# A change to a kernel

A Trainium2 kernel in Tile. Each change is traced through the code before it is run; then its result is given, and at the end why.

## The inputs

From the reference program:

~~~python
kernel_name = 'mk_seq_preln_d4_jaxref_r8_3be235'
~~~

The reference program's inputs, by name, type and shape:

~~~text
L0_attn_x: float32 [2, 1024, 128]
L0_attn_ln_g: float32 [128]
L0_attn_ln_b: float32 [128]
L0_attn_W_in: float32 [128, 512]
L0_attn_conv_w: float32 [256, 4]
L0_attn_conv_b: float32 [256]
L0_attn_W_xp: float32 [256, 40]
L0_attn_W_dt: float32 [8, 256]
L0_attn_b_dt: float32 [256]
L0_attn_A_log: float32 [256, 16]
L0_attn_D_param: float32 [256]
L0_attn_W_out: float32 [256, 128]
L0_attn_res_scale: float32 [1]
L0_ffn_wg: float32 [32, 128]
L0_ffn_w1: float32 [32, 128, 128]
L0_ffn_w2: float32 [32, 128, 128]
L0_ffn_w3: float32 [32, 128, 128]
L0_ffn_sw1: float32 [128, 128]
L0_ffn_sw2: float32 [128, 128]
L0_ffn_sw3: float32 [128, 128]
L1_attn_wq: float32 [128, 128]
L1_attn_w_down: float32 [128, 64]
L1_attn_wk_up: float32 [64, 128]
L1_attn_wv_up: float32 [64, 128]
L1_attn_wo: float32 [128, 128]
L1_ffn_router_w: float32 [128, 8]
L1_ffn_router_b: float32 [8]
L1_ffn_w1: float32 [8, 128, 512]
L1_ffn_b1: float32 [8, 512]
L1_ffn_w2: float32 [8, 512, 128]
L1_ffn_b2: float32 [8, 128]
L1_ffn_ow1: float32 [128, 512]
L1_ffn_ob1: float32 [512]
L1_ffn_ow2: float32 [512, 128]
L1_ffn_ob2: float32 [128]
L2_attn_Wq: float32 [128, 128]
L2_attn_Wk: float32 [128, 128]
L2_attn_Wv: float32 [128, 128]
L2_attn_Wo: float32 [128, 128]
L2_ffn_weight: float32 [128, 128]
L2_ffn_alpha: float32 [1]
L2_ffn_bias: float32 [128]
L3_attn_qkv_w: float32 [128, 384]
L3_attn_qkv_b: float32 [384]
L3_attn_qn_scale: float32 [8]
L3_attn_qn_bias: float32 [8]
L3_attn_kn_scale: float32 [8]
L3_attn_kn_bias: float32 [8]
L3_attn_ttt_gate: float32 [128, 512]
L3_attn_ttt_val: float32 [128, 512]
L3_attn_ttt_proj: float32 [512, 128]
L3_attn_proj_w: float32 [128, 128]
L3_attn_proj_b: float32 [128]
L3_ffn_router_w: float32 [7, 128]
L3_ffn_w_gate: float32 [7, 128, 512]
L3_ffn_w_up: float32 [7, 128, 512]
L3_ffn_w_down: float32 [7, 512, 128]
L3_ffn_sw_gate: float32 [1, 128, 512]
L3_ffn_sw_up: float32 [1, 128, 512]
L3_ffn_sw_down: float32 [1, 512, 128]
~~~

## The kernel

This version passes the check below. Parts that the changes do not touch are left out, as marked.

~~~python
from contextlib import ExitStack
import numpy as np
import concourse.bass as bass
import concourse.tile as tile
from concourse import mybir
from concourse.ap import dram_disjoint_views
F32 = mybir.dt.float32
BF16 = mybir.dt.bfloat16
I32 = mybir.dt.int32
AF = mybir.ActivationFunctionType
ALU = mybir.AluOpType
AX = mybir.AxisListType
PSUM = bass.MemoryType.PSUM
DRAM = bass.MemoryType.DRAM
P = 128
N = 2048
NT = N // P
D = 128
B = 2
L = 1024
TPB = L // P
CH = 512
NCHUNK = N // CH
# ... lines 24 to 38 left out
def _constants():
# ... lines 40 to 52 left out
    inv = 1.0 / 10000.0 ** (np.arange(0, 8, 2, dtype=np.float32) / 8)
# ... lines 54 to 61 left out
class Net:
# ... lines 63 to 65 left out
    def pool(self, ctx, name, bufs=1, **kw):
        return ctx.enter_context(self.tc.tile_pool(name=name, bufs=bufs, **kw))
    def psum(self, ctx, name, bufs=1):
        return self.pool(ctx, name, bufs, space=PSUM)
    def evac(self, out, in_):
        self.turn ^= 1
        if self.turn:
            self.nc.vector.tensor_copy(out, in_)
        else:
            self.nc.scalar.copy(out, in_)
    def mm(self, out, lhsT, rhs, start=True, stop=True):
        self.nc.tensor.matmul(out, lhsT, rhs, start=start, stop=stop)
    def tr(self, out, in_):
        n = in_.shape[0]
        self.nc.tensor.transpose(out, in_, self.ident[:n, :n])
# ... lines 81 to 101 left out
    def transpose_tokens(self, src, dst, ps, tag="tp"):
        for g in range(NT // 4):
            t = ps.tile([P, CH], F32, tag=tag, name=tag)
            for j in range(4):
                self.tr(t[:, j * P : (j + 1) * P], src[:, 4 * g + j, :])
            self.evac(dst[:, g * CH : (g + 1) * CH], t)
# ... lines 108 to 164 left out
    def setup(self):
# ... lines 166 to 173 left out
        at = 0
# ... lines 175 to 179 left out
        self.ones = c.tile([P, P], F32, tag="ones", name="ones")
# ... lines 181 to 199 left out
    def big(self):
        return self.wbig.tile([P, 12288], F32, tag="wbig", name="wbig")
    def mamba(self):
        nc, a, tc, x = self.nc, self.a, self.tc, self.x
        E2 = 2
        NS = 16
        with ExitStack() as ctx:
# ... lines 207 to 218 left out
            for n, name in enumerate(("conv_b", "b_dt", "D_param")):
                nc.sync.dma_start(vecs[:, n, :], a["L0_attn_" + name].rearrange("(h p) -> p h", p=P))
            ln = keep.tile([P, 2], F32, tag="ln", name="ln")
            for n, name in enumerate(("ln_g", "ln_b")):
                nc.sync.dma_start(ln[:, n : n + 1], a["L0_attn_" + name].unsqueeze(1))
            res = self.row(keep, a["L0_attn_res_scale"], 1, "res")
            am = keep.tile([P, E2, NS], F32, tag="am", name="am")
            nc.sync.dma_start(am, a["L0_attn_A_log"].rearrange("(h p) n -> p h n", p=P))
            nc.scalar.activation(am, am, AF.Exp)
            nc.vector.tensor_scalar_mul(am, am, -1.0)
# ... lines 229 to 233 left out
            for at in (32, 64):
                nc.vector.tensor_copy(
                    pick[at : at + NS], self.ident[at : at + NS, at : at + NS].unsqueeze(2).to_broadcast([NS, NS, P])
                )
            u2 = keep.tile([P, E2, N], F32, tag="u2", name="u2")
            zs = keep.tile([P, E2, N], F32, tag="zs", name="zs")
            dt = keep.tile([P, E2, N], F32, tag="dt", name="dt")
            dtu = keep.tile([P, E2, N], F32, tag="dtu", name="dtu")
            xd = keep.tile([96, N], F32, tag="xd", name="xd")
            with ExitStack() as ctx2:
                pa = self.pool(ctx2, "m_a", side="right")
                ps = self.psum(ctx2, "m_ps", bufs=4)
                xnT = pa.tile([P, N], F32, tag="xnT", name="xnT")
                with ExitStack() as ctx3:
                    pl = self.pool(ctx3, "m_l", side="right")
                    h1 = pl.tile([P, NT, D], F32, tag="h1", name="h1")
                    h2 = pl.tile([P, NT, D], F32, tag="h2", name="h2")
                    self.layernorm(x, h1, pl, "l1")
                    self.layernorm(h1, h2, pl, "l2")
# ... lines 253 to 255 left out
                    for g in range(NCHUNK):
                        t = ps.tile([P, CH], F32, tag="a", name="tp")
                        for j in range(4):
                            self.tr(t[:, j * P : (j + 1) * P], h2[:, 4 * g + j, :])
# ... lines 260 to 264 left out
                for hf in range(E2):
                    up = pc.tile([P, B, L + 3], F32, tag="up", name="up")
                    nc.gpsimd.memset(up[:, :, 0:3], 0.0)
                    for g in range(NCHUNK):
# ... lines 269 to 271 left out
                        self.evac(up[:, g // 2, o : o + CH], t)
                    cv = pc.tile([P, B, L], F32, tag="cv", name="cv")
# ... lines 274 to 280 left out
                    nc.scalar.activation(
                        u2[:, hf, :].rearrange("p (b l) -> p b l", b=B), cv, AF.Silu
                    )
                    for g in range(NCHUNK):
# ... lines 285 to 287 left out
                for g in range(NCHUNK):
# ... lines 289 to 292 left out
                    self.evac(xd[:, s], t[:96, :])
                    for hf in range(E2):
                        t = ps.tile([P, CH], F32, tag="a", name="dt")
                        self.mm(t, w_dt[:, hf * P : (hf + 1) * P], xd[0:8, s])
                        bias = vecs[:, 1, hf : hf + 1]
# ... lines 298 to 301 left out
                        nc.scalar.activation(r, t, AF.Relu, bias=bias)
                        nc.scalar.activation(e, t, AF.Abs, bias=bias)
                        nc.scalar.activation(e, e, AF.Exp, scale=-1.0)
# ... lines 305 to 310 left out
            with ExitStack() as ctx2:
                sc = self.pool(ctx2, "m_sc", bufs=2, side="right")
                ps_y = self.psum(ctx2, "m_y")
                ps_b = self.psum(ctx2, "m_b", bufs=2)
                for b in range(B):
                    tok = slice(b * L, (b + 1) * L)
                    y = [ps_y.tile([P, L], F32, tag=f"y{hf}", name=f"y{hf}") for hf in range(E2)]
                    for n in range(NS):
                        bc = []
                        for at in (32, 64):
# ... lines 321 to 327 left out
                            bc.append(t)
                        for hf in range(E2):
                            dA = sc.tile([P, L], F32, tag="dA", name="dA")
                            dBu = sc.tile([P, L], F32, tag="dBu", name="dBu")
                            h = sc.tile([P, L], F32, tag="h", name="h")
                            nc.scalar.activation(dA, dt[:, hf, tok], AF.Exp, scale=am[:, hf, n : n + 1])
# ... lines 334 to 336 left out
                            for g in range(2):
                                s = slice(g * CH, (g + 1) * CH)
                                self.mm(y[hf][:, s], self.ident, h[:, s], start=n == 0, stop=n == NS - 1)
                    for hf in range(E2):
                        yt = sc.tile([P, L], F32, tag="dA", name="yt")
# ... lines 342 to 354 left out
    def load_moe0(self):
        nc, a = self.nc, self.a
        t = self.big()
        v = t.rearrange("p (k e h) -> p k e h", k=3, e=32)
        for s in range(0, 32, 8):
            for k, name in enumerate(("w1", "w3", "w2")):
# ... lines 361 to 368 left out
    def moe0(self, wts):
        nc, a, x = self.nc, self.a, self.x
        E, CAP, K = 32, 320, 4
        w1, w3, w2 = wts[:, 0], wts[:, 1], wts[:, 2]
        with ExitStack() as ctx:
            po = self.pool(ctx, "e_one")
            sw = po.tile([P, 3, P], F32, tag="sw", name="sw")
            for k, name in enumerate(("sw1", "sw3", "sw2")):
# ... lines 377 to 381 left out
            xfT = po.tile([P, N], F32, tag="xfT", name="xfT")
# ... lines 383 to 385 left out
            with ExitStack() as ctx2:
# ... lines 387 to 389 left out
                t = ps2.tile([P, CH], F32, tag="tp", name="wgp")
                self.tr(t[:, :E], wg)
# ... lines 392 to 402 left out
                kg, _ = self.topk_mask(gm, 4, 8, seg8, pr, "g")
                ke = pr.tile([P, NT, E], F32, tag="ke", name="ke")
                nc.vector.tensor_copy(
                    ke.rearrange("p n (g e) -> p n g e", g=8), kg.unsqueeze(3).to_broadcast([P, NT, 8, 4])
# ... lines 407 to 410 left out
                sel, _ = self.topk_mask(mk, K, E, seg32, pr, "e")
# ... lines 412 to 417 left out
                nc.vector.reciprocal(ws, ws)
                nc.vector.tensor_tensor(wt, wt, ws.unsqueeze(2).to_broadcast([P, NT, E]), ALU.mult)
# ... lines 420 to 422 left out
                nc.vector.tensor_tensor(
                    pos, pos, self.slot0.unsqueeze(1).to_broadcast([P, NT, E]), ALU.add
# ... lines 425 to 430 left out
                for k in range(K):
                    hit = pr.tile([P, NT, E], F32, tag="sco", name="hit")
                    nc.vector.tensor_tensor(
                        hit, pos, v8[:, :, k : k + 1].to_broadcast([P, NT, E]), ALU.is_equal
# ... lines 435 to 448 left out
            with ExitStack() as ctx2:
# ... lines 450 to 452 left out
                for g in range(NCHUNK):
# ... lines 454 to 467 left out
                for pr_ in range(E // 2):
# ... lines 469 to 474 left out
                    for j in range(4):
                        self.tr(ta[:, j * P : (j + 1) * P], xe[:, j, :])
                    self.tr(tb, xe[:, 4, :])
                    self.evac(xeT[:, 0:512], ta)
                    self.evac(xeT[:, 512:640], tb)
# ... lines 480 to 499 left out
                    self.evac(oe[:, 0:4, :], oa)
                    self.evac(oe[:, 4, :], ob)
# ... lines 502 to 515 left out
    def attn1(self, load_next=None):
        nc, a, x, tc = self.nc, self.a, self.x, self.tc
        H, HD = 16, 8
        scale = float(1.0 / np.sqrt(np.float32(HD)))
        with ExitStack() as ctx:
# ... lines 521 to 523 left out
            vs = [po.tile([P, TPB, H, HD + 1], F32, tag=f"v{b}", name="v") for b in range(B)]
            for t in vs:
                nc.gpsimd.memset(t[:, :, :, HD : HD + 1], 1.0)
# ... lines 527 to 530 left out
            for n in range(3):
                s = []
                for k, m in enumerate("qk"):
                    t = po.tile([P, 4, L], BF16, tag=f"{m}s{n}", name=f"{m}s")
                    nc.sync.dma_start(
                        t[72:79].rearrange("p j (i t) -> p (j i) t", t=P),
                        fixed[:, k : k + 1, :].to_broadcast([7, 4 * TPB, P]),
                    )
                    s.append(t)
                sets.append(s)
# ... lines 541 to 546 left out
            with ExitStack() as ctx2:
                pl = self.pool(ctx2, "a_l")
                pt = self.pool(ctx2, "a_t", bufs=2)
                ps = self.psum(ctx2, "a_ps", bufs=6)
                wq = pl.tile([P, 2, D], F32, tag="wq", name="wq")
                nc.sync.dma_start(wq[:, 0, :], a["L1_attn_wq"])
                wd = pl.tile([P, 64], F32, tag="wd", name="wd")
                nc.sync.dma_start(wd, a["L1_attn_w_down"])
                wk = pl.tile([64, 2, D], F32, tag="wk", name="wk")
                nc.sync.dma_start(wk[:, 0, :], a["L1_attn_wk_up"])
                wv = pl.tile([64, D], F32, tag="wv", name="wv")
                nc.sync.dma_start(wv, a["L1_attn_wv_up"])
                cs = pl.tile([P, 2, L], F32, tag="cs", name="cs")
# ... lines 560 to 564 left out
                h = pl.tile([P, NT, D], F32, tag="h", name="h")
                hT = pl.tile([P, N], F32, tag="hT", name="hT")
                latT = pl.tile([64, N], F32, tag="latT", name="latT")
                self.layernorm(x, h, pl, "l")
                self.transpose_tokens(h, hT, ps, "a")
                for g in range(NCHUNK):
# ... lines 571 to 573 left out
                    self.evac(latT[:, s], t[:64, :])
                for g in range(NCHUNK):
                    s = slice(g * CH, (g + 1) * CH)
                    l = slice(g % 2 * CH, (g % 2 + 1) * CH)
                    for m, (w, src) in enumerate(((wq, hT), (wk, latT))):
                        rot = []
                        for k in range(2):
                            t = ps.tile([P, CH], F32, tag="a", name="qk")
# ... lines 582 to 584 left out
                            rot.append(r)
# ... lines 586 to 590 left out
                    for n in range(4 * g, 4 * g + 4):
                        t = ps.tile([P, D], F32, tag="a", name="v")
                        self.mm(t, latT[:, n * P : (n + 1) * P], wv)
                        nc.scalar.copy(
                            vs[n // TPB][:, n % TPB, :, 0:HD], t.rearrange("p (h c) -> p h c", h=H)
# ... lines 596 to 598 left out
            ps_s = self.psum(ctx, "a_s", bufs=3)
# ... lines 600 to 604 left out
            def maxima(u, half):
# ... lines 606 to 632 left out
                nr = pn.tile([P, 4, 4], F32, tag="nr", name="nr")
                nc.gpsimd.tensor_copy(nb[:, 0], nm)
                nc.gpsimd.tensor_tensor(nr, nm, nb[:, 0], ALU.subtract)
                nc.gpsimd.tensor_copy(nb[:, 1], nr)
                nc.gpsimd.tensor_tensor(nb[:, 2], nr, nb[:, 1], ALU.subtract)
                def place():
                    t = ps_s.tile([12, CH], BF16, tag="s", name="nmT")
# ... lines 640 to 644 left out
                    nc.scalar.copy(r, t)
# ... lines 646 to 648 left out
                later.append([5, place])
            outs = {}
            def attend(u, qc):
# ... lines 652 to 655 left out
                last = 4 * qc + 3
                def values(kb, at, p):
                    for j in range(4):
                        self.mm(
                            o[32 * j : 32 * j + HD + 1, at:], vs[b][:, kb, 4 * g + j, :],
                            p[:, j, : CH - at], start=kb == 0, stop=kb == last,
                        )
                waiting = None
                for kb in range(last + 1):
# ... lines 665 to 668 left out
                    kk = slice(kb * P, (kb + 1) * P)
                    p = pw.tile([P, 4, CH], F32, tag="p", name="p", bufs=3)
                    for pr in (1, 0):
                        ss = [ps_s.tile([P, CH], F32, tag="s", name="sT") for _ in range(2)]
                        for jj in range(2):
                            j = 2 * pr + jj
                            for r, f, l in ((79, 0, d), (75, d, w)):
                                if l > f:
                                    self.mm(ss[jj][:, f:l], ks[:r, j, kk], qs[:r, j, q0 + f : q0 + l])
                        for jj in range(2):
                            nc.scalar.activation(p[:, 2 * pr + jj, :w], ss[jj][:, :w], AF.Exp, scale=scale)
                        yield 0.3 + 2 * w / 1200
                    if waiting is not None:
                        values(*waiting)
                    waiting = (kb, at, p)
                def end(waiting=waiting, oS=outs[b, qc]):
                    values(*waiting)
                    nc.scalar.copy(oS[:, g, :], o)
                    if g == 3:
                        self.outputs(oS, wo, b * TPB + 4 * qc, pw, ps_s, later)
                later.append([1, end])
            if load_next is not None:
# ... lines 691 to 694 left out
    def stacks(self, tag):
        return [
            [self.dram.tile([16 * r, L], BF16, name=f"{tag}{m}{b}", tag=f"{tag}{m}{b}") for m, r in (("q", 24), ("k", 40))]
            for b in range(B)
        ]
    def split3(self, v, keys, g, stacks, pool):
# ... lines 701 to 703 left out
        nc.scalar.copy(hi, v)
        nc.gpsimd.tensor_tensor(r, v, hi, ALU.subtract)
        nc.scalar.copy(mid, r)
# ... lines 707 to 711 left out
    def expand(self, u, sets, stacks):
        for dst, src in zip(sets[u % 3], stacks[u // 4]):
            v = src.rearrange("(h r) n -> r h n", h=16)[:, 4 * (u % 4) : 4 * (u % 4) + 4, :]
            for s in range(3):
                at = 0 if dst is sets[u % 3][0] else 8 * s
                self.nc.sync.dma_start(dst[24 * s : 24 * s + 24], v[at : at + 24])
    def interleave(self, M, A, maxima, attend, placed, expand, later):
# ... lines 719 to 726 left out
        while A:
            u, part = A[0]
            can_m = bool(M) and (M[0][0] < 3 or all(v > M[0][0] - 3 for v, _ in A))
            can_a = (u, part) in placed
            if can_m and not (can_a and max(ta, ready[u, part]) <= tm):
# ... lines 732 to 735 left out
                if c is None:
# ... lines 737 to 740 left out
            elif can_a:
# ... lines 742 to 745 left out
                if c is None:
                    A.pop(0)
                    if all(v != u for v, _ in A) and u + 3 < 8:
# ... lines 749 to 754 left out
    def outputs(self, o, wo, n, pw, ps, later):
        steps = [self.project1(o[:, :, i * P : (i + 1) * P], wo, n + i, pw, ps) for i in range(4)]
        for k in range(6):
            for i in range(4):
                if 0 <= k - i < 3:
                    later.append([len(later) + 1, steps[i][k - i]])
    def project1(self, o, wo, n, pw, ps):
        nc, x = self.nc, self.x
        st = {}
        def first():
            t = ps.tile([P, 4, P], F32, tag="s", name="ot")
            for g in range(4):
                self.tr(t[:, g, :], o[:, g, :])
            th = t.rearrange("p g (j c) -> p (g j) c", j=4)
            rs = pw.tile([P, 16], F32, tag="rs", name="rs")
            nc.vector.reciprocal(rs, th[:, :, 8])
            st["os"] = pw.tile([P, 16, 8], F32, tag="os", name="os", bufs=3)
            nc.vector.tensor_tensor(
                st["os"], th[:, :, 0:8], rs.unsqueeze(2).to_broadcast([P, 16, 8]), ALU.mult
            )
        def second():
            t = ps.tile([P, 4, P], F32, tag="s", name="oT")
            self.tr(t[:, 0, :], st["os"].rearrange("p h d -> p (h d)"))
            st["oT"] = pw.tile([P, P], F32, tag="oT", name="oT", bufs=3)
            nc.scalar.copy(st["oT"], t[:, 0, :])
# ... lines 780 to 784 left out
    def load_moe1(self):
        nc, a = self.nc, self.a
        t = self.big()
# ... lines 788 to 797 left out
    def moe1(self, wts):
        nc, a, x = self.nc, self.a, self.x
        E, CAP = 8, 160
        w1, w2 = wts
        with ExitStack() as ctx:
# ... lines 803 to 818 left out
            xfT = po.tile([P, N], F32, tag="xfT", name="xfT")
            vm = po.tile([P, NT], F32, tag="vm", name="vm")
            self.layernorm(x, xf, po, "l")
            with ExitStack() as ctx2:
# ... lines 823 to 830 left out
                nc.vector.tensor_tensor(pb, lg, rb.unsqueeze(1).to_broadcast([P, NT, E]), ALU.add)
                self.softmax(pb, pb, E, pr)
                sel, _ = self.topk_mask(pb, 1, E, seg8, pr, "e")
# ... lines 834 to 837 left out
                nc.vector.tensor_tensor(
                    pos, pos, self.slot1.unsqueeze(1).to_broadcast([P, NT, E]), ALU.add
# ... lines 840 to 858 left out
            for g in range(NCHUNK):
                hT = wk.tile([P, 4, CH], F32, tag="hT", name="hT")
                for c in range(4):
                    t = ps_h.tile([P, CH], F32, tag="h", name="h")
                    self.mm(t, ow1[:, c * P : (c + 1) * P], xfT[:, g * CH : (g + 1) * CH])
                    nc.scalar.activation(hT[:, c, :], t, AF.Relu, bias=ob1[:, c : c + 1])
# ... lines 865 to 871 left out
                nc.vector.tensor_tensor(os_, o, ob2.unsqueeze(1).to_broadcast([P, 4, D]), ALU.add)
# ... lines 873 to 880 left out
            for c in range(0, 10, 4):
                m = min(4, 10 - c)
                t = ps_o.tile([P, CH], F32, tag="o", name="tp")
                for j in range(m):
                    self.tr(t[:, j * P : (j + 1) * P], xe[:, c + j, :])
                self.evac(xeT[:, c * P : (c + m) * P], t[:, : m * P])
            for e in range(E):
                hT = wk.tile([P, 4, CAP], F32, tag="hTe", name="hTe")
                for c in range(4):
                    t = ps_h.tile([P, CH], F32, tag="h", name="h")
                    self.mm(t[:, :CAP], w1[:, e, c * P : (c + 1) * P], xeT[:, e * CAP : (e + 1) * CAP])
                    nc.scalar.activation(hT[:, c, :], t[:, :CAP], AF.Relu, bias=b1[:, e, c : c + 1])
# ... lines 893 to 913 left out
    def attn2(self):
        nc, a, x, tc = self.nc, self.a, self.x, self.tc
        H, HD, KW = 16, 8, 192
        scale = float(1.0 / HD**0.5)
        with ExitStack() as ctx:
# ... lines 919 to 921 left out
            nc.vector.tensor_copy(maskq, self.bandq.unsqueeze(1).to_broadcast([P, 3, KW]))
            nc.vector.memset(maskq[:, 0, 0:64], NEG)
            maskk = po.tile([P, 2, KW], BF16, tag="maskk", name="maskk")
            nc.vector.tensor_copy(maskk, self.bandk.unsqueeze(1).to_broadcast([P, 2, KW]))
            vs = [po.tile([P, TPB, H, HD + 1], F32, tag=f"v{b}", name="v") for b in range(B)]
            for t in vs:
                nc.gpsimd.memset(t[:, :, :, HD : HD + 1], 1.0)
# ... lines 929 to 931 left out
            for n in range(3):
                s = [po.tile([P, 4, L], BF16, tag=f"{m}s{n}", name=f"{m}s") for m in "qk"]
                nc.sync.dma_start(
                    s[1][72:75].rearrange("p j (i t) -> p (j i) t", t=P),
                    fixed.unsqueeze(1).to_broadcast([3, 4 * TPB, P]),
                )
                sets.append(s)
# ... lines 939 to 942 left out
            with ExitStack() as ctx2:
                pl = self.pool(ctx2, "b_l")
                pt = self.pool(ctx2, "b_t", bufs=2)
                ps = self.psum(ctx2, "b_ps", bufs=6)
                raw = pl.tile([P, 4, D], F32, tag="raw", name="raw")
                for k, name in enumerate(("Wq", "Wk", "Wv", "Wo")):
                    nc.sync.dma_start(raw[:, k, :], a["L2_attn_" + name])
                t = ps.tile([P, 4, D], F32, tag="a", name="wtp")
                for k in range(4):
                    self.tr(t[:, k, :], raw[:, k, :])
                nc.vector.tensor_copy(wT, t)
                h = pl.tile([P, NT, D], F32, tag="h", name="h")
                hT = pl.tile([P, N], F32, tag="hT", name="hT")
                self.layernorm(x, h, pl, "l")
                self.transpose_tokens(h, hT, ps, "a")
                for g in range(NCHUNK):
                    s = slice(g * CH, (g + 1) * CH)
                    for k in range(2):
                        t = ps.tile([P, CH], F32, tag="a", name="qk")
# ... lines 962 to 968 left out
                    for n in range(4 * g, 4 * g + 4):
                        t = ps.tile([P, D], F32, tag="a", name="v")
                        self.mm(t, hT[:, n * P : (n + 1) * P], wT[:, 2, :])
                        nc.scalar.copy(
                            vs[n // TPB][:, n % TPB, :, 0:HD], t.rearrange("p (h c) -> p h c", h=H)
# ... lines 974 to 976 left out
            ps_s = self.psum(ctx, "b_s", bufs=3)
# ... lines 978 to 982 left out
            def maxima(u, half):
# ... lines 984 to 1008 left out
                nr = pn.tile([P, 4, 4], F32, tag="nr", name="nr")
                nc.gpsimd.tensor_copy(nb[:, 0], nm)
                nc.gpsimd.tensor_tensor(nr, nm, nb[:, 0], ALU.subtract)
                nc.gpsimd.tensor_copy(nb[:, 1], nr)
                nc.gpsimd.tensor_tensor(nb[:, 2], nr, nb[:, 1], ALU.subtract)
                def place():
                    t = ps_s.tile([12, CH], BF16, tag="s", name="nmT")
# ... lines 1016 to 1020 left out
                    nc.scalar.copy(r, t)
# ... lines 1022 to 1024 left out
                later.append([5, place])
            outs = {}
            def attend(u, _):
# ... lines 1028 to 1030 left out
                def values(kb, p, before):
# ... lines 1032 to 1034 left out
                    for k in range(2):
                        c = (kb + k) % 4 * P
                        for j in range(4):
                            self.mm(
                                o[32 * j : 32 * j + HD + 1, c : c + P], vs[b][:, kb + k, 4 * g + j, :],
                                p[:, j, k * KW : k * KW + P], stop=kb + k == 0,
                            )
                        if kb + k:
                            q = p if k else before
                            at = (k ^ 1) * KW + P
                            for j in range(4):
                                self.mm(
                                    o[32 * j : 32 * j + HD + 1, c : c + 64], vs[b][:, kb + k - 1, 4 * g + j, :],
                                    q[:, j, at : at + 64], start=False,
                                )
                    if kb % 4 == 2:
                        oS = outs[b, qc]
                        nc.scalar.copy(oS[:, g, :], o)
                        if g == 3:
                            self.outputs(oS, wT[:, 3, :], b * TPB + 4 * qc, pw, ps_s, later)
                for kb in range(0, TPB, 2):
                    p = pw.tile([P, 4, 2 * KW], F32, tag="p", name="p", bufs=4)
                    w = 2 * KW if kb < TPB - 2 else KW + P
                    for pr in (1, 0):
                        ss = [ps_s.tile([P, CH], F32, tag="s", name="sT") for _ in range(2)]
                        for jj in range(2):
                            self.mm(ss[jj][:, :w], self.eye, maskk.rearrange("p c w -> p (c w)")[:, :w], stop=False)
                        for k in range(2):
                            k0 = (kb + k) * P
                            wk = min(KW, L - k0)
                            for jj in range(2):
                                j = 2 * pr + jj
                                self.mm(
                                    ss[jj][:, k * KW : k * KW + wk], ks[:75, j, k0 : k0 + P],
                                    qs[:75, j, k0 : k0 + wk], start=False, stop=k == 1,
                                )
                        for jj in range(2):
                            nc.scalar.activation(p[:, 2 * pr + jj, :w], ss[jj][:, :w], AF.Exp, scale=scale)
                        yield 1.0
                    if waiting is not None:
# ... lines 1075 to 1077 left out
                later.append([1, lambda: values(*waiting)])
# ... lines 1079 to 1083 left out
    def ternary(self):
        nc, a, x = self.nc, self.a, self.x
        with ExitStack() as ctx:
# ... lines 1087 to 1092 left out
            bias = self.row(po, a["L2_ffn_bias"], D, "bias")
# ... lines 1094 to 1096 left out
            self.mm(t[:, 0:1], self.ones, dl[:, 0:1])
# ... lines 1098 to 1103 left out
            nc.vector.tensor_scalar_mul(wt, wt, alpha)
            wT = po.tile([P, D], F32, tag="wT", name="wT")
            t = ps1.tile([P, P], F32, tag="s", name="wtp")
            self.tr(t, wt)
            nc.vector.tensor_copy(wT, t)
            h = po.tile([P, NT, D], F32, tag="h", name="h")
            hT = po.tile([P, N], F32, tag="hT", name="hT")
            self.layernorm(x, h, po, "l")
            self.transpose_tokens(h, hT, ps)
            for g in range(4):
                s = slice(4 * g, 4 * g + 4)
                nc.gpsimd.tensor_tensor(
                    x[:, s, :], x[:, s, :], bias.unsqueeze(1).to_broadcast([P, 4, D]), ALU.add
                )
                t = ps.tile([P, 4, D], F32, tag="o", name="o")
                for j in range(4):
# ... lines 1120 to 1166 stand in the diff
        LR, STEPS = 0.1, 2
        with ExitStack() as ctx:
            po = self.pool(ctx, "l_one")
# ... lines 1170 to 1180 stand in the diff
            nc.sync.dma_start(val, a["L3_attn_ttt_val"])
            proj = po.tile([P, 4, D], F32, tag="proj", name="proj")
            nc.sync.dma_start(proj, a["L3_attn_ttt_proj"].rearrange("(c p) d -> p c d", p=P))
            pjT = po.tile([P, W], F32, tag="pjT", name="pjT")
            pw = po.tile([P, D], F32, tag="pw", name="pw")
            nc.sync.dma_start(pw, a["L3_attn_proj_w"])
            pb = self.row(po, a["L3_attn_proj_b"], D, "pb")
            qkv = po.tile([P, NT, 3 * D], F32, tag="qkv", name="qkv")
            qT = po.tile([P, N], F32, tag="qT", name="qT")
            kT = po.tile([P, N], F32, tag="kT", name="kT")
            with ExitStack() as ctx2:
                pl = self.pool(ctx2, "l_l")
                pt = self.pool(ctx2, "l_lt", bufs=2)
                ps = self.psum(ctx2, "l_ps", bufs=3)
                t = ps.tile([P, W], F32, tag="tp", name="pj")
# ... lines 1196 to 1205 stand in the diff
                self.layernorm(x, h, pl, "l")
                self.transpose_tokens(h, hT, ps)
                for i in range(NT):
                    t = ps.tile([P, 3 * D], F32, tag="tp", name="qkv")
                    self.mm(t, hT[:, i * P : (i + 1) * P], qw)
                    nc.vector.tensor_tensor(qkv[:, i, :], t, qb, ALU.add)
                    sq = pt.tile([P, 2 * H, HD], F32, tag="sq", name="sq")
                    nc.scalar.activation(sq.rearrange("p h d -> p (h d)"), qkv[:, i, 0 : 2 * D], AF.Square)
                    nc.vector.tensor_reduce(n2[:, i, :], sq, AX.X, ALU.add)
                nc.scalar.activation(n2, n2, AF.Sqrt)
                nc.vector.tensor_scalar_add(n2, n2, 1e-6)
                nc.vector.reciprocal(n2, n2)
                for i in range(NT):
                    qk = qkv[:, i, 0 : 2 * D].rearrange("p (h d) -> p h d", d=HD)
# ... lines 1220 to 1235 stand in the diff
                        tk = slice(i * P, (i + 1) * P)
                        kt = qkv[:, i, D : 2 * D]
                        G = ps.tile([P, W], F32, tag="big", name="G")
                        V = ps.tile([P, W], F32, tag="big", name="V")
                        self.mm(G, kT[:, tk], gate)
                        self.mm(V, kT[:, tk], val)
                        sg = wk.tile([P, W], F32, tag="sg", name="sg")
                        s = wk.tile([P, W], F32, tag="s", name="s")
                        vs = wk.tile([P, W], F32, tag="vs", name="vs")
                        hh = wk.tile([P, W], F32, tag="hh", name="hh")
                        sp = wk.tile([P, W], F32, tag="sp", name="sp")
                        nc.scalar.activation(sg, G, AF.Sigmoid)
                        nc.scalar.copy(vs, V)
                        nc.vector.tensor_tensor(s, G, sg, ALU.mult)
                        nc.vector.tensor_tensor(sp, G, s, ALU.subtract)
                        nc.vector.tensor_tensor(hh, s, vs, ALU.mult)
                        nc.vector.scalar_tensor_tensor(sp, sp, 1.0, sg, ALU.add, ALU.mult)
                        t = ps.tile([P, W], F32, tag="big", name="hT")
                        for c in range(4):
                            self.tr(t[:, c * P : (c + 1) * P], hh[:, c * P : (c + 1) * P])
                        hT = wk.tile([P, 4, P], F32, tag="hT", name="hT")
                        nc.scalar.copy(hT.rearrange("p c t -> p (c t)"), t)
                        t = ps_s.tile([P, P], F32, tag="sm", name="pred")
                        for c in range(4):
                            self.mm(t, hT[:, c, :], proj[:, c, :], start=c == 0, stop=c == 3)
                        dp = wk.tile([P, D], F32, tag="dp", name="dp")
                        nc.vector.tensor_tensor(dp, t, qkv[:, i, 2 * D :], ALU.subtract)
                        t = ps_s.tile([P, P], F32, tag="sm", name="dpT")
                        self.tr(t, dp)
                        dpT = wk.tile([P, P], F32, tag="dpT", name="dpT")
                        nc.scalar.copy(dpT, t)
                        dh = ps.tile([P, W], F32, tag="big", name="dh")
                        self.mm(dh, dpT, pjT)
                        dV = wk.tile([P, W], F32, tag="dV", name="dV")
                        dG = wk.tile([P, W], F32, tag="dG", name="dG")
                        nc.vector.tensor_tensor(dV, dh, s, ALU.mult)
                        nc.vector.tensor_tensor(dG, dh, vs, ALU.mult)
                        nc.gpsimd.tensor_tensor(dG, dG, sp, ALU.mult)
                        st, en = i == 0, i == NT - 1
# ... lines 1275 to 1281 stand in the diff
                    for c in range(4):
                        self.tr(t[:, c * P : (c + 1) * P], pjT[:, c * P : (c + 1) * P])
                    nc.vector.tensor_copy(proj.rearrange("p c d -> p (c d)"), t)
            with ExitStack() as ctx2:
                wk = self.pool(ctx2, "l_o", bufs=2)
                ps = self.psum(ctx2, "l_ops", bufs=2)
                for g in range(NCHUNK):
                    s = slice(g * CH, (g + 1) * CH)
                    o1 = ps.tile([P, CH], F32, tag="o1", name="o1")
                    for c in range(4):
                        G = ps.tile([P, CH], F32, tag="G", name="G")
                        V = ps.tile([P, CH], F32, tag="V", name="V")
                        self.mm(G, gate[:, c * P : (c + 1) * P], qT[:, s])
                        self.mm(V, val[:, c * P : (c + 1) * P], qT[:, s])
                        hq = wk.tile([P, CH], F32, tag="hq", name="hq")
                        nc.scalar.activation(hq, G, AF.Silu)
# ... lines 1298 to 1300 left out
                    self.evac(o1s, o1)
# ... lines 1302 to 1305 left out
                    nc.gpsimd.tensor_tensor(
                        x[:, ts_, :], x[:, ts_, :], pb.unsqueeze(1).to_broadcast([P, 4, D]), ALU.add
                    )
                    nc.vector.tensor_tensor(x[:, ts_, :], x[:, ts_, :], t, ALU.add)
    def load_moe3(self):
        nc, a = self.nc, self.a
        v = self.big().rearrange("p (e k h) -> p e k h", e=8, k=3)
# ... lines 1313 to 1321 left out
    def moe3(self, wts):
        nc, a, x = self.nc, self.a, self.x
        E = 7
        with ExitStack() as ctx:
# ... lines 1326 to 1331 left out
            xfT = po.tile([P, N], F32, tag="xfT", name="xfT")
            cw = po.tile([P, NT, 8], F32, tag="cw", name="cw")
            self.layernorm(x, xf, po, "l")
            with ExitStack() as ctx2:
                ps1 = self.psum(ctx2, "g_ps1")
                ps2 = self.psum(ctx2, "g_ps2", bufs=2)
                t = ps2.tile([P, CH], F32, tag="tp", name="rwp")
                self.tr(t[:, :E], rw)
# ... lines 1340 to 1352 left out
                nc.vector.reciprocal(den, den)
                c7 = cw[:, :, 0:E]
                nc.vector.tensor_tensor(
                    c7, l8[:, :, 0:E], m8[:, :, 0:1].to_broadcast([P, NT, E]), ALU.subtract
# ... lines 1357 to 1359 left out
                nc.vector.tensor_tensor(c7, c7, den.unsqueeze(2).to_broadcast([P, NT, E]), ALU.mult)
# ... lines 1361 to 1364 left out
            for g in range(NCHUNK):
                s = slice(g * CH, (g + 1) * CH)
                for e in range(E + 1):
                    hT = wk.tile([P, 4, CH], F32, tag="hT", name="hT")
                    for c in range(4):
                        hc = slice(c * P, (c + 1) * P)
                        G = ps.tile([P, CH], F32, tag="G", name="G")
                        U = ps.tile([P, CH], F32, tag="U", name="U")
                        self.mm(G, wts[:, e, 0, hc], xfT[:, s])
                        self.mm(U, wts[:, e, 1, hc], xfT[:, s])
                        nc.scalar.activation(hT[:, c, :], G, AF.Silu)
                        nc.vector.tensor_tensor(hT[:, c, :], hT[:, c, :], U, ALU.mult)
# ... lines 1377 to 1417 left out
def kernel(**inputs):
# ... lines 1419 to 1431 left out
    out = nc.dram_tensor("out_0_dram", (B, L, D), F32, kind="ExternalOutput").ap()
# ... lines 1433 to 1436 left out
~~~

## The check

Each version is built for the chip and then run in the instruction-level simulator with its race detector on. The run must end, and the outputs must be finite and agree with the reference within bounds. A version can fail by a data race, a semaphore race, a deadlock, NaN or inf, wrong values, a read of memory that it has not written, or a refusal by the build. The simulator fills memory that was never written with NaN and refuses most reads of bytes that still belong to an earlier tile. Tile gives a tile its slot at its first write; tiles of one tag take their slots in the order in which the code first writes them, while other ready work may be reordered; a deadlock over slots is found when the kernel is built.

## Change 1, to the kernel above

~~~diff
--- before.py
+++ after.py
@@ -1120,47 +1120,118 @@
                     n = 4 * g + j
                     self.mm(t[:, j, :], hT[:, n * P : (n + 1) * P], wT)
                 nc.vector.tensor_tensor(x[:, s, :], x[:, s, :], t, ALU.add)
-    def newton_schulz(self, accs, grad_scale, pool, ps, ps_s):
+    def newton_schulz(self, accs, grad_scale, pool, ps_a, ps, ps_s):
         nc = self.nc
         ca, cb, cc = 3.4445, -4.775, 2.0315
         W = 512
-        xs = []
+        R3 = range(3)
+        if self.nsc is None:
+            self.nsc = pool.tile([P, 2, P], F32, tag="diag", name="diag")
+            nc.gpsimd.tensor_scalar(self.nsc[:, 0, :], self.ident, ca, None, ALU.mult)
+            nc.gpsimd.tensor_scalar(self.nsc[:, 1, :], self.ident, cb, None, ALU.mult)
+        da, db = self.nsc[:, 0, :], self.nsc[:, 1, :]
+        def small(tag, n):
+            return pool.tile([P, P], F32, tag=f"{tag}{n}", name=f"{tag}{n}")
+        def gram(xt, n):
+            t = ps_a.tile([P, P], F32, tag=f"acc{n}", name=f"acc{n}")
+            for c in range(4):
+                self.mm(t, xt[:, c, :], xt[:, c, :], start=c == 0, stop=c == 3)
+            return t
+        def steps(am, rm, k):
+            pm = [None] * 3
+            for i in range(k):
+                q, last = [], i == k - 1
+                for n in R3:
+                    t = ps_a.tile([P, P], F32, tag=f"acc{n}", name="AR")
+                    self.mm(t, am[n], rm[n])
+                    q.append(small("Q", n))
+                    nc.vector.tensor_tensor(q[n], t, da, ALU.add)
+                if not last:
+                    u = []
+                    for n in R3:
+                        t = ps.tile([P, P], F32, tag="big", name="U")
+                        self.mm(t, am[n], q[n])
+                        u.append(small("U", n))
+                        nc.scalar.copy(u[n], t)
+                    for n in R3:
+                        t = ps_a.tile([P, P], F32, tag=f"acc{n}", name="A")
+                        self.mm(t, q[n], u[n])
+                        am[n], rm[n] = small("A", n), small("R", n)
+                        nc.vector.scalar_tensor_tensor(rm[n], t, cc, db, ALU.mult, ALU.add)
+                        nc.scalar.copy(am[n], t)
+                for n in R3:
+                    if i == 0:
+                        pm[n] = small("P", n) if last else q[n]
+                    else:
+                        t = ps.tile([P, P], F32, tag="big", name="P")
+                        self.mm(t, q[n], pm[n])
+                        pm[n] = small("P", n)
+                        if n % 2:
+                            nc.scalar.copy(pm[n], t)
+                        else:
+                            nc.vector.tensor_copy(pm[n], t)
+            return pm
+        xs, inv, inv2, am, rm = [], [], [], [], []
         for n, acc in enumerate(accs):
             g = pool.tile([P, W], F32, tag=f"X{n}", name=f"X{n}")
-            nc.scalar.mul(g, acc, grad_scale)
+            if n == 1:
+                nc.vector.tensor_scalar_mul(g, acc, grad_scale)
+            else:
+                nc.scalar.mul(g, acc, grad_scale)
             xs.append(g)
+        xts = []
         for n, g in enumerate(xs):
-            sq = pool.tile([P, W], F32, tag=f"XT{n}", name="sq")
-            ss = pool.tile([P, 1], F32, tag=f"ss{n}", name="ss")
-            nc.scalar.activation(sq, g, AF.Square, accum_out=ss)
-            t = ps_s.tile([P, P], F32, tag="sm", name="ss")
-            self.mm(t[:, 0:1], self.ones, ss)
-            nr = pool.tile([P, 1], F32, tag=f"nr{n}", name="nr")
-            nc.scalar.activation(nr, t[:, 0:1], AF.Sqrt)
-            nc.vector.tensor_scalar_add(nr, nr, 1e-7)
-            nc.vector.reciprocal(nr, nr)
-            nc.vector.tensor_scalar_mul(g, g, nr)
-        for _ in range(5):
-            for n, g in enumerate(xs):
-                t = ps.tile([P, W], F32, tag="big", name="xt")
-                for c in range(4):
-                    self.tr(t[:, c * P : (c + 1) * P], g[:, c * P : (c + 1) * P])
-                xt = pool.tile([P, 4, P], F32, tag=f"XT{n}", name="XT")
-                self.evac(xt, t)
-                t = ps_s.tile([P, P], F32, tag="sm", name="A")
-                for c in range(4):
-                    self.mm(t, xt[:, c, :], xt[:, c, :], start=c == 0, stop=c == 3)
-                am = pool.tile([P, P], F32, tag=f"A{n}", name="A")
-                bm = pool.tile([P, P], F32, tag=f"B{n}", name="B")
-                self.evac(am, t)
-                t = ps_s.tile([P, P], F32, tag="sm", name="AA")
-                self.mm(t, am, am)
-                nc.gpsimd.tensor_scalar(bm, am, cb, None, ALU.mult)
-                nc.vector.scalar_tensor_tensor(bm, t, cc, bm, ALU.mult, ALU.add)
-                t = ps.tile([P, W], F32, tag="big", name="BX")
-                self.mm(t, bm, g)
-                nc.vector.scalar_tensor_tensor(g, g, ca, t, ALU.mult, ALU.add)
-        return xs
+            t = ps.tile([P, W], F32, tag="big", name="xt")
+            for c in range(4):
+                self.tr(t[:, c * P : (c + 1) * P], g[:, c * P : (c + 1) * P])
+            xt = pool.tile([P, 4, P], F32, tag=f"XT{n}", name="XT")
+            self.evac(xt.rearrange("p c t -> p (c t)"), t)
+            xts.append(xt)
+        ss = pool.tile([P, 3], F32, tag="ss", name="ss")
+        for n, g in enumerate(xs):
+            sq = pool.tile([P, W], F32, tag="sq", name="sq")
+            nc.scalar.activation(sq, g, AF.Square, accum_out=ss[:, n : n + 1])
+        nr = pool.tile([P, 2, 3], F32, tag="nr", name="nr")
+        t = ps_s.tile([P, P], F32, tag="sm", name="ss")
+        self.mm(t[:, 0:3], self.ones, ss)
+        nc.scalar.activation(nr[:, 0, :], t[:, 0:3], AF.Sqrt)
+        nc.vector.tensor_scalar_add(nr[:, 0, :], nr[:, 0, :], 1e-7)
+        nc.vector.reciprocal(nr[:, 0, :], nr[:, 0, :])
+        nc.vector.tensor_tensor(nr[:, 1, :], nr[:, 0, :], nr[:, 0, :], ALU.mult)
+        for n in R3:
+            t = gram(xts[n], n)
+            am.append(small("A", n))
+            rm.append(small("R", n))
+            nc.vector.tensor_scalar_mul(am[n], t, nr[:, 1, n : n + 1])
+            nc.vector.scalar_tensor_tensor(rm[n], am[n], cc, db, ALU.mult, ALU.add)
+        pm = steps(am, rm, 3)
+        for n, g in enumerate(xs):
+            t = ps.tile([P, W], F32, tag="big", name="xt")
+            for c in range(4):
+                self.mm(t[:, c * P : (c + 1) * P], g[:, c * P : (c + 1) * P], pm[n])
+            xt = pool.tile([P, 4, P], F32, tag=f"XT{n}", name="XT")
+            v = xt.rearrange("p c t -> p (c t)")
+            if n == 1:
+                nc.scalar.activation(v, t, AF.Copy, scale=nr[:, 0, n : n + 1])
+            else:
+                nc.vector.tensor_scalar_mul(v, t, nr[:, 0, n : n + 1])
+            xts[n] = xt
+        for n in R3:
+            t = gram(xts[n], n)
+            am[n], rm[n] = small("A", n), small("R", n)
+            nc.vector.scalar_tensor_tensor(rm[n], t, cc, db, ALU.mult, ALU.add)
+            nc.scalar.copy(am[n], t)
+        for n, g in enumerate(xs):
+            t = ps.tile([P, W], F32, tag="big", name="x")
+            self.mm(t, pm[n], g)
+            nc.scalar.activation(g, t, AF.Copy, scale=nr[:, 0, n : n + 1])
+        pm = steps(am, rm, 2)
+        out = []
+        for n, g in enumerate(xs):
+            t = ps.tile([P, W], F32, tag="big", name="x")
+            self.mm(t, pm[n], g)
+            out.append(t)
+        return out
     def ttt(self):
         nc, a, x = self.nc, self.a, self.x
         H, HD, W = 16, 8, 512
@@ -1170,11 +1241,14 @@
             qw = po.tile([P, 3 * D], F32, tag="qw", name="qw")
             nc.sync.dma_start(qw, a["L3_attn_qkv_w"])
             qb = self.row(po, a["L3_attn_qkv_b"], 3 * D, "qb")
-            nsc = po.tile([P, 2, HD], F32, tag="nsc", name="nsc")
-            nbi = po.tile([P, 2, HD], F32, tag="nbi", name="nbi")
-            for k, name in enumerate(("qn", "kn")):
-                nc.sync.dma_start(nsc[:, k, :], a[f"L3_attn_{name}_scale"].partition_broadcast(P))
-                nc.sync.dma_start(nbi[:, k, :], a[f"L3_attn_{name}_bias"].partition_broadcast(P))
+            nsb = po.tile([P, 2, HD], F32, tag="nsb", name="nsb")
+            qsb = po.tile([P, 2], F32, tag="qsb", name="qsb")
+            for k, name in enumerate(("scale", "bias")):
+                nc.sync.dma_start(nsb[:, k, :], a[f"L3_attn_kn_{name}"].partition_broadcast(P))
+                for h in range(H):
+                    nc.sync.dma_start(
+                        qsb[h * HD : (h + 1) * HD, k : k + 1], a[f"L3_attn_qn_{name}"].unsqueeze(1)
+                    )
             gate = po.tile([P, W], F32, tag="gate", name="gate")
             nc.sync.dma_start(gate, a["L3_attn_ttt_gate"])
             val = po.tile([P, W], F32, tag="val", name="val")
@@ -1196,10 +1270,12 @@
                 for c in range(4):
                     self.tr(t[:, c * P : (c + 1) * P], proj[:, c, :])
                 nc.vector.tensor_copy(pjT, t)
-                sc = pl.tile([P, 2, H, HD], F32, tag="sc", name="sc")
-                bi = pl.tile([P, 2, H, HD], F32, tag="bi", name="bi")
-                nc.gpsimd.tensor_copy(sc, nsc.unsqueeze(2).to_broadcast([P, 2, H, HD]))
-                nc.gpsimd.tensor_copy(bi, nbi.unsqueeze(2).to_broadcast([P, 2, H, HD]))
+                sc = pl.tile([P, D], F32, tag="sc", name="sc")
+                bi = pl.tile([P, D], F32, tag="bi", name="bi")
+                for k, t in enumerate((sc, bi)):
+                    nc.gpsimd.tensor_copy(
+                        t.rearrange("p (h d) -> p h d", d=HD), nsb[:, k : k + 1, :].to_broadcast([P, H, HD])
+                    )
                 h = pl.tile([P, NT, D], F32, tag="h", name="h")
                 hT = pl.tile([P, N], F32, tag="hT", name="hT")
                 n2 = pl.tile([P, NT, 2 * H], F32, tag="n2", name="n2")
@@ -1220,16 +1296,24 @@
                     nc.vector.tensor_tensor(
                         qk, qk, n2[:, i, :].unsqueeze(2).to_broadcast([P, 2 * H, HD]), ALU.mult
                     )
-                    nc.gpsimd.tensor_tensor(qk, qk, sc.rearrange("p k h d -> p (k h) d"), ALU.mult)
-                    nc.gpsimd.tensor_tensor(qk, qk, bi.rearrange("p k h d -> p (k h) d"), ALU.add)
-                self.transpose_tokens(qkv[:, :, 0:D], qT, ps)
+                    kk = qkv[:, i, D : 2 * D]
+                    nc.gpsimd.tensor_tensor(kk, kk, sc, ALU.mult)
+                    nc.gpsimd.tensor_tensor(kk, kk, bi, ALU.add)
                 self.transpose_tokens(qkv[:, :, D : 2 * D], kT, ps)
+                for g in range(NCHUNK):
+                    t = ps.tile([P, CH], F32, tag="tp", name="tq")
+                    for j in range(4):
+                        self.tr(t[:, j * P : (j + 1) * P], qkv[:, 4 * g + j, 0:D])
+                    nc.scalar.activation(
+                        qT[:, g * CH : (g + 1) * CH], t, AF.Identity, bias=qsb[:, 1:2], scale=qsb[:, 0:1]
+                    )
             with ExitStack() as ctx2:
                 ns = self.pool(ctx2, "l_ns")
                 wk = self.pool(ctx2, "l_w", bufs=2)
                 ps_a = self.psum(ctx2, "l_acc")
                 ps = self.psum(ctx2, "l_big", bufs=4)
                 ps_s = self.psum(ctx2, "l_sm")
+                self.nsc = None
                 for _ in range(STEPS):
                     acc = [ps_a.tile([P, W], F32, tag=f"acc{n}", name=f"acc{n}") for n in range(3)]
                     for i in range(NT):
@@ -1275,7 +1359,7 @@
                         self.mm(acc[2], dp, hh, start=st, stop=en)
                         self.mm(acc[1], kt, dV, start=st, stop=en)
                         self.mm(acc[0], kt, dG, start=st, stop=en)
-                    xs = self.newton_schulz(acc, 2.0 / (N * D), ns, ps, ps_s)
+                    xs = self.newton_schulz(acc, 2.0 / (N * D), ns, ps_a, ps, ps_s)
                     for th, g in zip((gate, val, pjT), xs):
                         nc.vector.scalar_tensor_tensor(th, g, -LR, th, ALU.mult, ALU.add)
                     t = ps.tile([P, W], F32, tag="big", name="pj")
~~~

### Trace

1. The hunks, in order.
 - `newton_schulz` is rewritten and takes `ps_a` as well. New SBUF tags in its pool: `diag`, `Q0..2`, `U0..2`, `A0..2`, `R0..2`, `P0..2`, one `sq`, and `ss` and `nr` shared by the three matrices. `B{n}` goes. PSUM tags `acc0..2`, `big`, `sm` are used. It returns three PSUM tiles.
 - `ttt` constants: `nsc`/`nbi` become `nsb` [128,2,8] and `qsb` [128,2].
 - `sc`, `bi` shrink to [128,128].
 - The K half keeps scale and bias on gpsimd. The Q half gets them in the evacuation to `qT`.
 - `self.nsc = None` is set before the `STEPS` loop.
 - The call passes `ps_a`.

2. PSUM space. `ps_a` has tags `acc0..2` with one slot each, which is 3 banks. `ps` has `bufs=4` on `big`, 4 banks. `ps_s` has `sm`, 1 bank. The sum is 8, the number of banks the Trainium skill's PSUM page gives. The new [128,128] tiles under `acc{n}` fit in the slot of the [128,512] accumulator.

3. Do the accumulators leave their banks before `gram` takes them? They are read only by `nc.scalar.mul(g, acc, grad_scale)` or, for n = 1, `nc.vector.tensor_scalar_mul(g, acc, grad_scale)`. `gram` works on `xt`, which is transposed from those `g`. So every `acc{n}` is released by work that precedes the next first write of the tag.

4. The arithmetic. `xt[:, c, :]` is the transpose of the c-th 128 columns of X, so `gram` yields X Xᵀ. `am` is that times `nr[:, 1]`, the inverse norm squared. `rm = cc*A + cb*I`. `mm(t, am, rm)` with A symmetric is A·R, and adding `da` gives Q = aI + bA + cA². `u = A Q`, and `mm(t, q, u)` gives Q A Q, the next Gram matrix. The product of the Q's is collected in `pm`; three steps, a fresh Gram, then two steps make five. All factors are polynomials in one symmetric matrix, so the order of the products is immaterial. The formula agrees with the removed loop.

5. The slots behind `small`. `pool.tile([P, P], F32, tag=f"{tag}{n}", ...)` names no `bufs`. The pool is `ns = self.pool(ctx2, "l_ns")`, and `def pool(self, ctx, name, bufs=1, **kw)` gives one slot per tag. Each new tile of a tag must therefore wait for every access of its predecessor.

6. Tags `A`, `R`, `U` through `steps(am, rm, 3)`.
 - Trip i = 0: `self.mm(t, am[n], rm[n])` and `self.mm(t, am[n], q[n])` are the last reads of the old A and R. The new A and R are written from `t` of `self.mm(t, q[n], u[n])`, after those reads. U is read by that matmul alone.
 - Trip i = 1 repeats this.
 - Trip i = 2 is last and writes none of the three. No cycle lies here.

7. Tag `Q`, n = 0. Trip i = 0: `q.append(small("Q", n))` makes the first Q0 tile, written by `nc.vector.tensor_tensor(q[n], t, da, ALU.add)`. It is read for U and for A. Then, with `last` false since k = 3, `pm[n] = small("P", n) if last else q[n]` sets `pm[0]` to that same tile. There is no copy.

8. Trip i = 1: `q.append(small("Q", n))` makes a second Q0 tile and the vector add writes it. Is the first one free? Its remaining reader is in the same trip, lower down: `self.mm(t, q[n], pm[n])`, where `pm[0]` is the first Q0 tile and `q[0]` the second. That matmul needs the second Q0 written. The second Q0 needs the single slot. The slot is released only after that matmul. This is a closed circle of three edges.

9. Could something open it? Reordering cannot, because the matmul takes both tiles as operands, so both must be live at once, and tag `Q0` has one slot of 128*4 = 512 bytes a partition. The line that would use a separate tag, `small("P", n)`, is chosen only if `last` holds at i = 0, which needs k = 1; the calls have k = 3 and k = 2. The same holds for n = 1 and 2, and again for `steps(am, rm, 2)` at i = 1. The circle does not depend on data or timing.

10. Tag `P`, for contrast. At i = 2 the old P is read by the matmul into `big`, and the new P is written from that PSUM tile. The old one's last read precedes the new write, so one slot is enough.

11. PSUM returned from the function. Three `big` tiles are live in `out`, and `scalar_tensor_tensor(th, g, -LR, th, ...)` reads one PSUM operand each, which VectorE may do. The following `pj` tile takes the fourth slot. These are sound.

12. The Q path. `qsb[h*8:(h+1)*8, k]` is filled by 16 DMAs of [8,1] per k, so all 128 partitions are written before use as bias and scale. `qT` holds channel on the partition, so per-partition scale and bias are the right form. `sc` and `bi` take `nsb[:, k:k+1, :]` over 16 heads. Shapes agree.

13. Engine legality. The gpsimd operations read `self.ident`, `kk`, `sc`, `bi`, `nsb`, all SBUF. `nr` columns are [128,1] scalars. `diag` is written before its first read. SBUF growth is a few KiB and its total is not printed.

14. Weighing: the arithmetic, PSUM banks and Q/K hunk hold. The certain fault is the second `Q{n}` tile waiting on the first, which lives on as `pm[n]` until a matmul that reads the second. It arises in the first `newton_schulz` call on any schedule, so slot allocation is forecast to find a deadlock at build time, before any value is computed.

Verdict before the run: it deadlocks (chance of passing: 3 in 100).

### Result

The version deadlocked.

~~~text
DeadlockException: Deadlock detected!
Tile Q0_11230 (needed by I-11231, InstTensorTensor from kernel.py::1148) is waiting for a slot of tag 'Q0' (without tag= or offset=, a tile's tag is its name) of pool 'l_ns' (bufs=1); all of that tag's slots are held by Q0_11188.
Tile Q1_11234 (needed by I-11235, InstTensorTensor from kernel.py::1148) is waiting for a slot of tag 'Q1' (without tag= or offset=, a tile's tag is its name) of pool 'l_ns' (bufs=1); all of that tag's slots are held by Q1_11192.
Tile Q2_11238 (needed by I-11239, InstTensorTensor from kernel.py::1148) is waiting for a slot of tag 'Q2' (without tag= or offset=, a tile's tag is its name) of pool 'l_ns' (bufs=1); all of that tag's slots are held by Q2_11196.
If the tiles on a line above must be live at the same time, raise bufs= for their tag or give some of them another tag.
  line 1517, in kernel: with tile.TileContext(nc) as tc:
~~~

## Trying a fix

Steps 7 to 9 found it. In the message, `Q0_11188`, `Q1_11192` and `Q2_11196` hold the single slots of `l_ns`; `Q0_11230`, `Q1_11234` and `Q2_11238`, written at line 1148, wait. The first Q needs a tag of its own; `P{n}` is free then.

~~~diff
--- before.py
+++ after.py
@@ -1145,5 +1145,5 @@
                     t = ps_a.tile([P, P], F32, tag=f"acc{n}", name="AR")
                     self.mm(t, am[n], rm[n])
-                    q.append(small("Q", n))
+                    q.append(small("Q" if i else "P", n))
                     nc.vector.tensor_tensor(q[n], t, da, ALU.add)
                 if not last:
~~~

At i = 0 the product starts in `P{n}`; the later Q tiles use `Q{n}`. The new P is written from PSUM after the matmul that reads both, and the next call's first P follows the last matmul on `pm[n]`. No tag or slot is added. The risk is a fault the deadlock hid: a `Copy` with a pointer scale, or fp32 drift in the Gram recurrence. None is evident. Chance of passing: 85 in 100.

The patched version passed the check.

The run confirms that the patch cures the fault: the first Q tile no longer shares a tag with the second. It does not have a tag of its own, since it shares `P{n}` with the later products. It was not run on a chip. The change stays whole, with no slot added; the first product of `steps(am, rm, 2)` must now follow the last matmul on the earlier `pm[n]`, which the code issues before it anyway. By the code, `bufs=2` on the `Q` tags alone would also open the circle, for 3 * 512 = 1536 more bytes a partition; that was not run, and the room for it is not shown.

## Why change 1 failed

A tag's new tile gets its slot only after every access of the tile that holds it. Here the code's pool default gives the tag one slot, and the message names the tile that holds it. Before the change nothing could close such a circle: the removed loop used each `A{n}` and `B{n}` tile up in the trip that wrote it, and carried only `g`, updated in place, into the next.

On a chip. The build stops while the instructions are being ordered, so no program exists and nothing reaches a chip.

The trace in hindsight. The forecast was right. Step 8 decided it, with step 7 supplying the alias of `pm[0]` to the first Q0 tile. Step 1 has one slip, which does not touch the verdict: it lists `A0..2` among the new tags, but the removed loop already used `tag=f"A{n}"`. The message confirms steps 5 and 8 and fits the alias of step 7, which is read from the code. Step 9's extension to `steps(am, rm, 2)` follows from the code but was not run as such, because the build stopped. Step 13 left the SBUF total unformed; the patched version, which uses the same tags and slots, passed and so shows that the room existed. The trace named no second fault, and the patched version's run showed none.

To carry over. When a loop keeps a reference to a tile from an earlier trip, as `pm[n]` keeps `q[n]`, count how many tiles of that tag must be live at once and compare it with the `bufs` of the tag. The earlier tile must still be live if any later use of it depends on the new tile, as the matmul that reads both does here.
